# A change to a kernel

A Trainium2 kernel in raw Bass. Each change is traced through the code before it is run; then its result is given, and at the end why.

## The kernel

This version passes the check below. Parts that the changes do not touch are left out, as marked.

~~~python
import concourse.bass as bass
import numpy as np
from concourse import mybir
from contextlib import ExitStack
F32 = mybir.dt.float32
BF16 = mybir.dt.bfloat16
F32R = mybir.dt.float32r
ALU = mybir.AluOpType
ACT = mybir.ActivationFunctionType
AX = mybir.AxisListType.X
P = 128
NB, SEQ = 4, 256
QT = SEQ // P
TT_ = NB * QT
TOK = NB * SEQ
H = 16
DH0, DH1 = 64, 8
INNER = H * DH0
FF = 512
ADA = 576
AC = 96
OUT6 = 6 * P
MAGIC = 12582912.0
def columns(sizes):
    at, n = {}, 0
    for name, size in sizes:
        at[name] = (n, n + size)
        n += size
    return at, n
W0, W0N = columns([("mod", 768), ("qkv", 3 * INNER), ("out", INNER), ("w1", FF), ("w2", FF)])
W1, W1N = columns([("t1w1", P), ("t1w2", 2 * P), ("t2w1", P), ("t2w2", 2 * P), ("qkv", 3 * P), ("wo", P),
                   ("gate", FF), ("up", FF), ("down", FF)])
W2, W2N = columns([("wa0", P), ("wa1", 2 * ADA), ("wa3", OUT6), ("wa4", 6 * OUT6), ("wi", P), ("wf", P),
# ... lines 34 to 42 left out
QUANT = [("wa0", P * P), ("wa1", 2 * ADA * P), ("wa2", ADA * P), ("wa3", OUT6 * P), ("wa4", OUT6 * OUT6),
         ("wi", P * P), ("wf", P * P), ("wg", P * P), ("wo", P * P), ("wm1", 2 * FF * P), ("wm2", FF * P)]
QI = {name: n for n, (name, _) in enumerate(QUANT)}
TABLES = [("cos", QT * 2 * DH1), ("sin", QT * 2 * DH1), ("ident", P), ("blocks", P),
          ("sel", NB * P), ("inv_n", 11), ("pick", 4)]
def cond_seq_kernel(nc, x, w0, w1, w2, wa2, w3, col, row, adr, tab, out):
    ctx = ExitStack()
    with ctx:
        sems = {}
        def S(name):
            if name not in sems:
                sems[name] = ctx.enter_context(nc.semaphore(name))
            return sems[name]
        def sb(name, shape, dt=F32):
            return ctx.enter_context(nc.sbuf_tensor(name, shape, dt))
        w0s, w1s, w3s = sb("w0s", [P, W0N]), sb("w1s", [P, W1N]), sb("w3s", [P, W3N])
        w2s = sb("w2s", [P, W2N])
# ... lines 60 to 66 left out
        ones = sb("ones", [P, P])
        halves = sb("halves", [P, 8])
        def part(t, at, name, a=0, b=None):
            s, e = at[name]
            return t[:, s + a:(e if b is None else s + b)]
# ... lines 72 to 87 left out
        def views(area, *named):
            found, n = [], 0
            for shape in named:
                size = int(np.prod(shape))
                v = area[:, n:n + size]
                if len(shape) > 1:
                    names = "abc"[:len(shape)]
                    v = v.rearrange(f"p ({' '.join(names)}) -> p {' '.join(names)}",
                                    **{k: d for k, d in zip(names, shape)})
                found.append(v)
                n += size
            return found
# ... lines 100 to 103 left out
        wsum = sb("wsum", [P, len(QUANT)])
        wpart = sb("wpart", [P, 6])
        wclip = sb("wclip", [P, len(QUANT)])
        wscale = sb("wscale", [P, len(QUANT)])
# ... lines 108 to 114 left out
        with ExitStack() as ctx_area:
# ... lines 116 to 119 left out
            mrow = placed("mrow", [P, 2, SEQ], F32R)
        vtm = vpad[:, 16:].rearrange("p (t h d) -> p t h d", t=TT_, d=32)
        LAYER1_END = 8 * TOK + 16 + TT_ * H * 32 + 4 * P + 2 * SEQ
        AREA = H * SEQ + 8 * SEQ + QT * INNER + 3 * QT * SEQ + 2 * QT * SEQ + QT * INNER + 8 * SEQ
        area = sb("area", [P, AREA])
        areab = area[:, :].bitcast(BF16)
# ... lines 126 to 132 stand in the diff
        vs = vs.rearrange("p s (k d) -> p s k d", k=QT)
        pT, prob, more = (v.rearrange("p s (k q) -> p s k q", k=QT) for v in (pT, prob, more))
        prob = [prob[:, n] for n in range(4)] + [more[:, n] for n in range(2)]
        aT = aT.rearrange("p (c q) -> p c q", c=8)
        par, fT, fTm = views(area[:, :], (NB, OUT6), (TOK,), (TT_, P))
        U_AT = NB * OUT6 + TOK + TT_ * P
        u3, = views(area[:, U_AT:], (2, 3 * 4 * P))
        u3 = u3.rearrange("p h (j t d) -> p h j t d", j=3, t=4)
        hidn, = views(area[:, U_AT:], (TT_, FF))
        JUNK_AT = U_AT + TT_ * FF
        junk, qi, qiT, hq, hqT = views(areab[:, 2 * JUNK_AT:], (2, FF), (3, TT_, P), (3, TOK), (QT, FF), (2, 4, P))
        CTX_AT = JUNK_AT + (2 * FF + 2 * 3 * TOK + QT * FF + 2 * 4 * P) // 2
        ctx3, = views(area[:, CTX_AT:], (NB, P))
        NORMS_AT = CTX_AT + NB * P
        dev2, sq, top2, am2, qs = views(area[:, NORMS_AT:], (11, TT_), (11, TT_), (2, 12), (2, 12), (2, 12))
# ... lines 148 to 151 left out
        av = xT[:, :].rearrange("p (s n) -> p s n", s=2)
        qka = big[:, :].rearrange("p (s i t d) -> p s i t d", s=2, i=2, t=QT)
        junk1, = views(tb[:, 4:8, :].rearrange("p t d -> p (t d)").bitcast(BF16), (2, FF))
        aT1 = [tab_[:, 4 * n:4 * n + 4, :].rearrange("p t d -> p (t d)") for n in range(2)]
        a4 = w0s[0:NB, TOK + 512:TOK + 512 + 3 * 2 * ADA].rearrange("p (a n) -> p a n", a=3)
        params = adrs[:, 0:OUT6]
        w2q, wa2q = w2s[:, :].bitcast(BF16), wa2s[:, :].bitcast(BF16)
        l2q = w0s[:, :].bitcast(BF16)
        rounded_at = [tb[:, 3 * n:3 * n + 3, :].rearrange("p t d -> p (t d)") for n in range(2)]
        bank = [ctx.enter_context(nc.psum_tensor(f"bank{i}", [P, 512], F32)) for i in range(8)]
        bankb = [b[:, :].bitcast(BF16) for b in bank]
        block = ctx.enter_context(nc.Block())
# ... lines 164 to 169 left out
        DEVIATIONS = {"n1a": (1e-5, P), "n1b": (1e-5, P), "n2a": (1e-6, P), "h2": (1e-8, P), "oo": (1e-5, P),
# ... lines 171 to 174 left out
        NORMS = ["n0a", "n0b", "n1a", "n1b", "n3", "n3y"]
# ... lines 176 to 184 left out
        ADA_SHAPE = {"wa0": (1, P, P), "wa1": (1, P, 2 * ADA), "wa2": (6, AC, P), "wa3": (1, P, OUT6),
                     "wa4": (6, P, OUT6)}
        PAIRS = NB * H // 2
# ... lines 188 to 204 stand in the diff
            at = ch * {"wa0": P, "wa1": 2 * ADA, "wa2": P, "wa3": OUT6, "wa4": OUT6}[name] + lo
            width = P if name == "wa0" else 384
            t, base = (wa2q, 0) if name == "wa2" else (w2q, W2[name][0])
            start = 2 * (base + at // width * width) + at % width
            return t[:, start:start + hi - lo]
        def splits(width):
            return [(lo, min(lo + 384, width)) for lo in range(0, width, 384)]
# ... lines 212 to 243 left out
        def ring_free(entry):
# ... lines 245 to 247 left out
            kind, n, s = RING[k]
            if kind == "AP":
                return "ada_piece", ada_pieces(ADA_NAMES[n]) + s + 1
# ... lines 251 to 259 stand in the diff
            b, j = i // UNITS, i % UNITS
            if j < 4:
                return "a0_qv", 8 * b + j + 1
# ... lines 263 to 273 stand in the diff
            t = qka[:, b % 2, i].rearrange("p t (h r d) -> p (t h) r d", r=4, d=DH1)
            t = t[:, :, low::2, :] if i == 0 else t[:, :, 2 * low:2 * low + 2, :]
            return t.bitcast(dt) if dt is not F32 else t
# ... lines 277 to 281 left out
        def part_place(n):
            b, i, c = n // 4, n // 2 % 2, n % 2
            return (qaT, kaT)[i][:, 2 * c:2 * c + 2, b * SEQ:(b + 1) * SEQ]
# ... lines 285 to 289 left out
        def _(sp):
            sp.dma_start(cols[:, :], col).then_inc(S("col_in"), 16)
            sp.dma_start(xs[:, :, :], x.rearrange("(t p) d -> p t d", p=P)).then_inc(S("x_in"), 16)
            sp.dma_start(part(w0s, W0, "mod"), w0[:, 0:768]).then_inc(S("wmod_in"), 16)
            sp.dma_start(tabs[:, :], tab).then_inc(S("tab_in"), 16)
            for i in range(3):
                lo, hi = 768 + i * INNER, 768 + (i + 1) * INNER
                sp.dma_start(w0s[:, lo:hi], w0[:, lo:hi]).then_inc(S(("wq0_in", "wk0_in", "wv0_in")[i]), 16)
            sp.dma_start(rows[:, :], row[0, :].partition_broadcast(P)).then_inc(S("row_in"), 16)
            sp.dma_start(w0s[:, 768 + 3 * INNER:W0N], w0[:, 768 + 3 * INNER:W0N]).then_inc(S("w0_in"), 16)
            sp.dma_start(w1s[:, :], w1).then_inc(S("w1_in"), 16)
            sp.dma_start(w3s[:, :], w3).then_inc(S("w3_in"), 16)
            sp.dma_start(w2s[:, :], w2).then_inc(S("w2_in"), 16)
            sp.dma_start(wa2s[:, :], wa2).then_inc(S("w2_in"), 16)
            sp.dma_start(adrs[:, :], adr).then_inc(S("adr_in"), 16)
            for half in range(2):
                sp.wait_ge(S("result"), half + 1)
# ... lines 307 to 310 left out
        def _(pool):
            pool.memset(halves[:, :], -0.5).then_inc(S("const"), 1)
            pool.memset(ones[:, :], 1.0).then_inc(S("const"), 1)
            pool.memset(magic[:, 0:1], MAGIC).then_inc(S("magic"), 1)
            pool.memset(magic[:, 1:2], -MAGIC).then_inc(S("magic"), 1)
# ... lines 316 to 318 left out
            def normalised(p):
                pool.wait_ge(S("a0_rec"), p + 1)
                for n in (2 * p, 2 * p + 1):
                    pool.tensor_tensor(prob[n % SLOTS], prob[n % SLOTS],
                                       rrec0[:, n % 4, :].unsqueeze(2).to_broadcast([P, QT, SEQ]), ALU.mult
                                       ).then_inc(S("a0_nrm"), 1)
            def batch_rstd(b):
                pool.wait_ge(S("a0_variance"), b + 1)
# ... lines 327 to 333 stand in the diff
            pool.memset(vpad[:, :], 0.0).then_inc(S("v_zero"), 1)
# ... lines 335 to 340 stand in the diff
                    r = dev2[:, n, 4 * half:4 * half + 4]
                    if tag in STATS:
                        pool.wait_ge(S("stats"), nth(STATS, tag, half))
                        pool.tensor_scalar(r, mv[:, 4 * half:4 * half + 4, 1], eps, None, ALU.add
                                           ).then_inc(S("variance"), 1)
                    else:
                        pool.wait_ge(S("squared"), nth(SQUARED, tag, half))
                        pool.tensor_scalar(r, sq[:, n, 4 * half:4 * half + 4], 1.0 / width, eps, ALU.mult,
# ... lines 349 to 355 stand in the diff
                src, dst = part(w2s, W2, name), part(l2q, L2Q, name)
                pool.tensor_scalar(src, src, wscale[:, j:j + 1], MAGIC, ALU.mult, ALU.add).then_inc(S("wq_step"), 1)
                pool.wait_ge(S("wq_step"), steps[0] + 1)
                pool.tensor_scalar(src, src, MAGIC, 1.0, ALU.subtract, ALU.min).then_inc(S("wq_step"), 1)
                pool.wait_ge(S("wq_step"), steps[0] + 2)
                steps[0] += 2
                pool.tensor_scalar(dst, src, -1.0, None, ALU.max).then_inc(S("l2q"), 1)
            BEHIND = {"wa0": ("wi", "wf"), "wa1": ("wg", "wo"), "wa2": ("wm1",), "wa3": ("wm2",)}
            pool.wait_ge(S("x_ready"), 2)
            for c, (name, width) in enumerate(ADA_DEVIATIONS.items()):
                pool.wait_ge(S("ada_square"), c + 1)
                pool.tensor_scalar(a4s[:, 2:3], a4s[:, 2:3], 1.0 / width, 1e-6 if name == "wr" else 1e-8, ALU.mult,
# ... lines 368 to 372 left out
            deviation("n1b")
            for tag in list(DEVIATIONS)[2:]:
                if tag != "hh":
                    deviation(tag)
                else:
                    for t in range(TT_):
                        pool.wait_ge(S("m2_h"), t + 1)
                        pool.tensor_tensor(hidn[:, t, :], big[:, t * FF:(t + 1) * FF], part(rows, ROW, "nm2"),
                                           ALU.mult).then_inc(S("m2_hn"), 1)
# ... lines 382 to 384 left out
        def _(act):
            def acti(o, i, f, **kw):
                return nc.scalar.activation(o, i, f, **kw)
            act.wait_ge(S("col_in"), 16)
            acti(silu_c[:, :], part(cols, COL, "c"), ACT.Silu).then_inc(S("silu_c"), 1)
# ... lines 390 to 394 left out
            def squares(tag, half, src, into):
# ... lines 396 to 398 left out
                for t in half_of(half):
                    m = acti(into[:, half, (t % 4) * P:(t % 4 + 1) * P], src(t), ACT.Square,
# ... lines 401 to 405 left out
            def take_unit(i):
                b, j = i // UNITS, i % UNITS
                act.wait_ge(S("a0_unit"), i + 1)
                src = bank[unit_bank(i)][:, :]
                if j < 4:
                    acti(qT[:, b % 2, 2 * j:2 * j + 2, :], src.rearrange("p (c q) -> p c q", c=2), ACT.Copy,
                         scale=float(DH0) ** -0.5).then_inc(S("a0_qv"), 1)
                elif j >= 8:
                    u = j - 8
                    acti(vs[:, b % 2, u // 2, u % 2 * 512:(u % 2 + 1) * 512], src, ACT.Copy).then_inc(S("a0_qv"), 1)
            def exponents(n):
                act.wait_ge(S("a0_max"), n + 1)
                if n >= SLOTS:
                    act.wait_ge(S("a0_T"), n - SLOTS + 1)
                for q in range(QT):
# ... lines 421 to 432 stand in the diff
                src = wa2s[:, lo:lo + n] if name == "wa2" else part(w2s, W2, name, lo, lo + n)
                if u == 0:
                    act.wait_ge(S("magic"), 2)
                    act.wait_ge(S("wscale"), 1)
                if u >= 2:
                    act.wait_ge(S("wq"), u - 1)
                acti(rounded_at[u % 2][0:r, 0:n], src, ACT.Identity, scale=wscale[0:r, j:j + 1], bias=magic[0:r, 0:1]
                     ).then_inc(S("wq_round"), 1)
            def signs(u):
                name, lo, n = PIECES[u]
                r = AC if name == "wa2" else P
                act.wait_ge(S("wq_round"), u + 1)
                acti((wa2q if name == "wa2" else w2q)[:, 2 * (lo + (0 if name == "wa2" else W2[name][0])):][:, 0:n],
# ... lines 446 to 469 stand in the diff
                     bias=part(cols, COL, ("t1b1", "t2b1")[i])).then_inc(S("hid1"), 1)
            for half in range(2):
                modulated("n0b", half, lambda b: mod0[:, 4, b:b + 1], lambda b: mod0[:, 3, b:b + 1])
            for u in range(8):
                act.wait_ge(S("m0_hmm"), u + 1)
                j, half = u % 4, u // 4
                acti(big[:, j * TOK + half * 512:j * TOK + half * 512 + 512], bank[u][:, :], ACT.Gelu,
                     bias=part(cols, COL, "b1", j, j + 1)).then_inc(S("m0_h"), 1)
            act.wait_ge(S("x_ready"), 1)
            squares("n1a", 0, lambda t: xs[:, t, :], junk1)
            act.wait_ge(S("ada_cols"), 1)
            modulated("n1a", 0, lambda b: ada1[:, 0, b:b + 1], lambda b: ada1[:, 1, b:b + 1])
            act.wait_ge(S("x_ready"), 2)
            squares("n1a", 1, lambda t: xs[:, t, :], junk1)
            modulated("n1a", 1, lambda b: ada1[:, 0, b:b + 1], lambda b: ada1[:, 1, b:b + 1])
            def high_parts(b):
                for i, x_ in enumerate((ta, tb)):
                    if b >= 2:
                        act.wait_ge(S("a1_part"), 4 * (b - 2) + 2 * (i + 1))
                    acti(hi_of(b, i), x_[:, b * QT:(b + 1) * QT, :].rearrange("p t (h d) -> p (t h) d", d=DH1)
                         .unsqueeze(2).to_broadcast([P, QT * H, 2, DH1]), ACT.Copy).then_inc(S("a1_hi"), 1)
# ... lines 491 to 500 left out
            acti(SRC["wa0"], SRC["wa0"], ACT.Silu).then_inc(S("silu_row"), 1)
            def ada_square(name):
                n, width = list(ADA_DEVIATIONS).index(name), ADA_DEVIATIONS[name]
                acti(a4[:, 1, 0:width], SRC[name], ACT.Square, accum_out=a4s[:, 2:3]).then_inc(S("ada_square"), 1)
            def ada_result(name, s):
                act.wait_ge(S("ada_worth"), ADA_NAMES.index(name) + 1)
                lo, hi = splits(ADA_SHAPE[name][2])[s]
# ... lines 508 to 511 left out
            def weave(i):
                if i == WEAVE["wa2"] - 1:
                    act.wait_ge(S("ada_piece"), ada_pieces("wa2"))
                    acti(a4[:, 0, 0:ADA], a4[:, 2, 0:ADA], ACT.Silu).then_inc(S("silu_row"), 1)
# ... lines 516 to 531 left out
            def take_outputs(half):
                act.wait_ge(S("a1_aTmm"), half + 1)
                acti(aT1[half], (bank[6] if half else ring_bank("T", 0, 0))[:, :], ACT.Copy).then_inc(S("a1_aT"), 1)
# ... lines 535 to 537 left out
            def take_maxima(c):
# ... lines 539 to 541 left out
                acti(mrow[:, c % 2, :], ring_bank("M", c, 0)[:, 0:SEQ], ACT.Copy).then_inc(S("a1_M"), 1)
# ... lines 543 to 548 left out
            def take_values(b):
# ... lines 550 to 552 left out
                acti(av[:, b % 2, :], bank[7][:, :], ACT.Copy).then_inc(S("a1_av"), 1)
# ... lines 554 to 581 left out
            def turned(k):
                name, half = WHOLE[k]
                act.wait_ge(S("whole_T"), k + 1)
                acti(qiT[:, PLACE[name], half * 512:half * 512 + 512], bankb[6 + k % 2][:, 0:512],
                     ACT.Copy).then_inc(S("whole_Ts"), 1)
# ... lines 587 to 602 left out
            def forgets_T(half):
                act.wait_ge(S("h2_fT"), half + 1)
                acti(fT[:, half * 512:half * 512 + 512], bank[half][:, :], ACT.Copy).then_inc(S("h2_fTs"), 1)
# ... lines 606 to 641 left out
            def hidden_turned(t):
                act.wait_ge(S("m2_hqT"), t + 1)
                acti(hqT[:, t % 2, :, :], bankb[t % 2][:, 0:512], ACT.Copy).then_inc(S("m2_hqTs"), 1)
# ... lines 645 to 669 left out
            def exp_queries(half):
                act.wait_ge(S("l3_qsub"), half + 1)
                h4 = slice(4 * half, 4 * half + 4)
                acti(ta[:, h4, :], ta[:, h4, :], ACT.Exp).then_inc(S("l3_qexp"), 1)
            exp_queries(0)
            for half in range(2):
                act.wait_ge(S("l3_kT"), half + 1)
                acti(tb[:, 4 * half:4 * half + 4, :], two(half), ACT.Copy).then_inc(S("l3_kt"), 1)
            exp_queries(1)
            for half in range(2):
                act.wait_ge(S("l3_qT"), half + 1)
                acti(xT[:, half * 512:half * 512 + 512], bank[3 + half][:, :], ACT.Copy).then_inc(S("l3_q"), 1)
                act.wait_ge(S("l3_y"), half + 1)
                acti(ta[:, 4 * half:4 * half + 4, :], two(half), ACT.Copy).then_inc(S("l3_ys"), 1)
# ... lines 684 to 686 left out
        def _(pe):
            mm = nc.tensor.matmul
# ... lines 689 to 691 left out
            for j in range(6):
                m = mm(bank[0][:, 4 * j:4 * j + 4], part(w0s, W0, "mod", j * P, (j + 1) * P), silu_c[:, :],
# ... lines 694 to 696 left out
            for b in range(NB):
                for g in range(2):
                    o = (b % 2) * 2 * P + g * P
                    m = mm(bank[1 + b // 2][:, o:o + P], silu_rep[:, b, :],
                           part(w0s, W0, "mod", (3 * g + 2) * P, (3 * g + 3) * P), start=True, stop=True)
# ... lines 702 to 711 left out
            def unit(i):
                b, j = i // UNITS, i % UNITS
                if i < 8:
                    pe.wait_ge(S("xT"), (1, 1, 2, 4)[i % 4])
                else:
# ... lines 717 to 724 stand in the diff
                    for cc in range(2):
                        at = (j // 4) * INNER + (2 * (j % 4) + cc) * P
                        m = mm(to[:, cc * SEQ:(cc + 1) * SEQ], part(w0s, W0, "qkv", at, at + P), rhs,
                               start=True, stop=True)
                else:
                    pe.wait_ge(S("wv0_in"), 16)
                    u = j - 8
                    m = mm(to[:, :], xT[:, b * SEQ + u // 2 * P:b * SEQ + (u // 2 + 1) * P],
                           part(w0s, W0, "qkv", 2 * INNER + u % 2 * 512, 2 * INNER + (u % 2 + 1) * 512),
                           start=True, stop=True)
                m.then_inc(S("a0_unit"), 1)
            def pair_scores(p):
                b, c = p // 8, p % 8
                pe.wait_ge(S("a0_qv"), 8 * b + c // 2 + 1)
                pe.wait_ge(S("a0_k"), 4 * b + c // 2 + 1)
                if p >= 2:
                    pe.wait_ge(S("a0_exp"), 2 * p - 2)
                for q in range(QT):
                    for a in range(2):
                        r = slice(a * DH0, (a + 1) * DH0)
                        m = mm(bank[(2 * p + a) % 4][:, q * SEQ:(q + 1) * SEQ], qT[r, b % 2, c, q * P:(q + 1) * P],
                               kT[r, b % 2, c, :], start=True, stop=True)
                        if q == QT - 1:
                            m.then_inc(S("a0_S"), 1)
            def turn0(n):
                pe.wait_ge(S("a0_nrm"), n + 1)
                if n < 4:
                    pe.wait_ge(S("a0_k"), 4)
                if n >= 2:
                    pe.wait_ge(S("a0_pT"), n - 1)
                for k in range(QT):
                    for q in range(QT):
                        m = nc.tensor.transpose(bank[4 + n % 2][:, k * SEQ + q * P:k * SEQ + (q + 1) * P],
# ... lines 758 to 811 stand in the diff
                       start=True, stop=True)
            m.then_inc(S("t_mm"), 1)
            pe.wait_ge(S("hid1"), 2)
            for i in range(2):
                for half in range(2):
                    m = mm(bank[4][:, 8 * i + 4 * half:8 * i + 4 * half + 4],
# ... lines 818 to 820 left out
            for half in range(2):
                m = mm(bank[4][:, 16 + 4 * half:20 + 4 * half], part(w3s, W3, "emb", half * P, (half + 1) * P),
                       silu_c[:, :], start=True, stop=True)
            m.then_inc(S("cond_mm"), 1)
            pe.wait_ge(S("a0_y"), NB)
            normed_T("n0b", 0)
            normed_T("n0b", 1)
            def down_half(tag, w, at, name, half, to, ready):
                pe.wait_ge(S(ready[0]), ready[1])
                for t in half_of(half):
                    for j in range(4):
                        m = mm(two(to)[:, t % 4, :], big[:, j * TOK + t * P:j * TOK + (t + 1) * P],
# ... lines 833 to 857 left out
            for n in range(4 * NB):
# ... lines 859 to 862 left out
                for g in range(2):
                    for t in range(QT):
                        m = nc.tensor.transpose(bank[6 + n % 2][:, g * SEQ + t * P:g * SEQ + (t + 1) * P],
# ... lines 866 to 868 left out
            def ring_enter(*entry):
                before = ring_free(entry)
                if before:
                    pe.wait_ge(S(before[0]), before[1])
# ... lines 873 to 879 left out
                                            ident[0:NB, 0:NB])
                m.then_inc(S("ada_qT"), 1)
# ... lines 882 to 888 stand in the diff
                    m = mm(to[0:NB, 0:hi - lo], a4T[0:r, ch, :], ada_weight(name, ch, lo, hi),
                           start=(ch == 0), stop=(ch == n - 1))
# ... lines 891 to 904 left out
            def outputs(half):
                pe.wait_ge(S("a1_aT"), half + 1)
                to = bank[5] if half else ring_enter("O", 0, 0)
                for t in half_of(half):
                    m = mm(to[:, (t % 4) * P:(t % 4 + 1) * P], aT1[half][:, (t % 4) * P:(t % 4 + 1) * P],
# ... lines 910 to 1135 left out
        def _(dve):
# ... lines 1137 to 1156 left out
            def wait_dev(tag, half):
                dve.wait_ge(S("deviation"), nth(DEVIATIONS, tag, half))
# ... lines 1159 to 1201 left out
            def worths(tag, half, at, n, weight, step):
# ... lines 1203 to 1210 left out
                V.scalar_tensor_tensor(a, a, 1.0 / 127.0, wclip[:, QI[weight]:QI[weight] + n].unsqueeze(2)
                                       .to_broadcast([P, n, 4]), ALU.mult, ALU.mult).then_inc(S("l2_scale"), 1)
# ... lines 1213 to 1260 left out
                V.tensor_reduce(nmax[:, c % 2, :, h % 8], ring_bank("S", n, 0)[:, :].rearrange("p (q k) -> p q k", q=QT),
                                AX, ALU.max, negate=True).then_inc(S("a1_max"), 1)
            def maxima(c):
# ... lines 1264 to 1266 left out
                src = nmax[:, c % 2].rearrange("p q (g r) -> p q r g", r=4)
# ... lines 1268 to 1272 left out
                link(V.tensor_copy(column(0).bitcast(F32R), src))
                tt(column(1), src, column(0), ALU.subtract).then_inc(S("a1_hl"), 1)
            def normalise(b):
# ... lines 1276 to 1278 left out
                src = ring_bank("F", b, 0)[:, :].rearrange("p (q h e) -> p q h e", q=QT, e=16)
                link(V.reciprocal(rrec[:, :, :], src[:, :, :, DH1]))
                tt(att1[:, b * QT:(b + 1) * QT, :].rearrange("p q (h d) -> p q h d", d=DH1), src[:, :, :, 0:DH1],
                   rrec[:, :, :].unsqueeze(3).to_broadcast([P, QT, H, DH1])).then_inc(S("a1_norm"), 1)
            def take_keys(i):
                b, j = i // UNITS, i % UNITS
                if 4 <= j < 8:
                    dve.wait_ge(S("a0_unit"), i + 1)
                    V.tensor_copy(kT[:, b % 2, 2 * (j - 4):2 * (j - 4) + 2, :].rearrange("p c k -> p (c k)"),
                                  bank[unit_bank(i)][:, :]).then_inc(S("a0_k"), 1)
            def top0(n):
                dve.wait_ge(S("a0_S"), n + 1)
                V.tensor_reduce(nmax0[:, n % 4, :], bank[n % 4][:, :].rearrange("p (q k) -> p q k", q=QT), AX,
                                ALU.max, negate=True).then_inc(S("a0_max"), 1)
# ... lines 1293 to 1299 stand in the diff
                if p >= 2:
# ... lines 1301 to 1310 stand in the diff
                link(tt(xb, xb, yb[:, :, :], ALU.add))
                for q in range(QT):
                    m = V.bn_stats(bns[:, q, :], xs[:, b * QT + q, :])
                link(m)
                for q in range(QT):
                    m = V.bn_aggr(mv[:, q, :], bns[:, q, :])
                link(m)
                ts(rstd[:, 0:QT], mv[:, 0:QT, 1], 1e-5, None, ALU.add).then_inc(S("a0_variance"), 1)
            def batch_normed(b):
                dve.wait_ge(S("a0_rstd"), b + 1)
                for q in range(QT):
                    t = b * QT + q
                    m = ts(xn[:, t, :], xs[:, t, :], mv[:, q, 0:1], rstd[:, q:q + 1], ALU.subtract, ALU.mult)
                m.then_inc(S("a0_normed"), 1)
            def weight_sum(k):
                name = SUMS[k]
                if k == 0:
                    dve.wait_ge(S("w2_in"), 32)
                if name == "wa4":
                    after(sums_made[0])
                    V.tensor_reduce(wsum[:, QI[name]:QI[name] + 1], wpart[:, :], AX, ALU.add).then_inc(S("wsum"), 1)
                elif name.startswith("wa4_"):
                    ch = int(name[4:])
                    m = V.tensor_reduce(wpart[:, ch:ch + 1], part(w2s, W2, "wa4", ch * OUT6, (ch + 1) * OUT6), AX,
                                        ALU.add, apply_absolute_value=True)
                    if ch == 5:
                        sums_made[0] = mark(m)
                elif name == "wi":
                    V.tensor_reduce(wsum[:, QI["wi"]:QI["wo"] + 1],
                                    part(w2s, W2, "wi", 0, 4 * P).rearrange("p (w d) -> p w d", d=P), AX, ALU.add,
                                    apply_absolute_value=True)
                else:
                    r, src = (AC, wa2s[:, :]) if name == "wa2" else (P, part(w2s, W2, name))
                    V.tensor_reduce(wsum[0:r, QI[name]:QI[name] + 1], src, AX, ALU.add, apply_absolute_value=True)
            sums_made = [0]
            scales_made = [0]
            def weight_scales(k):
                if k == 0:
                    dve.wait_ge(S("wsum_out"), 1)
                    scales_made[0] = mark(tt(wclip[:, :], wclip[:, :], part(tabs, TAB, "inv_n")))
                elif k == 1:
                    after(scales_made[0])
                    scales_made[0] = mark(ts(wclip[:, :], wclip[:, :], 1e-5, None, ALU.max))
# ... lines 1354 to 1392 stand in the diff
            dve.wait_ge(S("cond_mm"), 1)
            link(tt(ada1[:, 0:2, :], bank[4][:, 0:8].rearrange("p (j b) -> p j b", b=NB),
                    part(cols, COL, "t1b2").unsqueeze(2).to_broadcast([P, 2, NB]), ALU.add))
            link(tt(ada1[:, 2:4, :], bank[4][:, 8:16].rearrange("p (j b) -> p j b", b=NB),
                    part(cols, COL, "t2b2").unsqueeze(2).to_broadcast([P, 2, NB]), ALU.add))
            for i, w in ((0, "wn1"), (2, "wn2")):
                link(ts(ada1[:, i, :], ada1[:, i, :], 1.0, part(cols, COL, w), ALU.add, ALU.mult))
# ... lines 1400 to 1402 left out
            link(V.scalar_tensor_tensor(emb3[:, 1, :], emb3[:, 0, :], part(cols, COL, "snb"), emb3[:, 1, :],
                                        ALU.mult, ALU.add))
            ts(emb3[:, 0, :], emb3[:, 0, :], part(cols, COL, "sng"), None, ALU.mult).then_inc(S("ada_cols"), 1)
# ... lines 1406 to 1414 left out
            rms_norm("n1a", 0)
# ... lines 1416 to 1456 left out
            def weave(i):
                for n, name in enumerate(ADA_NAMES):
# ... lines 1459 to 1465 left out
                    if s == USE:
# ... lines 1467 to 1469 left out
                        V.scalar_tensor_tensor(row, SRC[name], a4s[:, 2:3], part(adrs, ADR, "na" + name[2]),
                                               ALU.mult, ALU.mult).then_inc(S("ada_row"), 1)
# ... lines 1472 to 1478 left out
                    if s == SCALE:
                        dve.wait_ge(S("ada_worth"), n + 1)
                        ts(row, row, a4s[:, 4:5], MAGIC, ALU.mult, ALU.add).then_inc(S("ada_row"), 1)
                    if s == CLIP:
                        dve.wait_ge(S("ada_row"), 3 * n + 2)
                        ts(row, row, MAGIC + 127.0, MAGIC - 128.0, ALU.min, ALU.max).then_inc(S("ada_row"), 1)
                    if s == TAKE:
                        dve.wait_ge(S("ada_qT"), n + 1)
                        ts(a4T[0:r, 0:chs, :], ring_bank("AT", n, 0)[0:r, 0:4 * chs].rearrange("p (c b) -> p c b", b=NB), MAGIC, None,
                           ALU.subtract).then_inc(S("ada_qTs"), 1)
# ... lines 1489 to 1497 left out
                if i == WEAVE["wr"] + USE:
                    dve.wait_ge(S("ada_rstd"), 5)
                    V.scalar_tensor_tensor(SRC["wa4"], SRC["wr"], a4s[:, 2:3], part(adrs, ADR, "wr"), ALU.mult,
                                           ALU.mult).then_inc(S("ada_src"), 1)
                    dve.wait_ge(S("ada_src"), 3)
            def attention_out(half):
                dve.wait_ge(S("a1_ymm"), half + 1)
                h4 = slice(4 * half, 4 * half + 4)
                src = (bank[5] if half else ring_bank("O", 0, 0))[:, :].rearrange("p (t d) -> p t d", d=P)
# ... lines 1507 to 1564 left out
            for half in range(2):
# ... lines 1566 to 1571 left out
                for b in (2 * half, 2 * half + 1):
                    V.tensor_tensor_scan(xT[:, b * SEQ:(b + 1) * SEQ], fT[:, b * SEQ:(b + 1) * SEQ],
                                         bank[2 + half][:, (b % 2) * SEQ:(b % 2 + 1) * SEQ], 0.0,
                                         ALU.mult, ALU.add).then_inc(S("h2_scan"), 1)
# ... lines 1576 to 1607 left out
            def hidden(t):
                dve.wait_ge(S("m2_silu"), t + 1)
                hid = big[:, t * FF:(t + 1) * FF]
                V.scalar_tensor_tensor(hid, bank[2 * (t % 2) + 3][:, :], am2[:, t // 4, 0, t % 4:t % 4 + 1], hid,
                                       ALU.mult, ALU.mult).then_inc(S("m2_h"), 1)
            def hidden_whole(t):
# ... lines 1614 to 1623 left out
                ts(hq[:, t % 2, :], o, MAGIC, MAGIC, ALU.add, ALU.subtract).then_inc(S("m2_hq"), 1)
# ... lines 1625 to 1662 left out
            for half in range(2):
                hs = heads_of(half)
                for t in half_of(half):
                    dve.wait_ge(S("l3_qv"), t // 2 * 2 + 2)
                    src = bank[2 + t // 2][:, (t % 2) * 2 * P:(t % 2 + 1) * 2 * P]
# ... lines 1668 to 1672 left out
                tt(qh[:, hs, :], qh[:, hs, :], by_head(qmx[:, hs]), ALU.subtract).then_inc(S("l3_qsub"), 1)
            for half in range(2):
# ... lines 1675 to 1682 left out
                for b in (2 * half, 2 * half + 1):
                    V.scalar_tensor_tensor(ctx3[:, b, :], two(2 + 3 * half)[:, b, :], ks[:, b:b + 1], part(tabs, TAB, "blocks"),
                                           ALU.mult, ALU.mult).then_inc(S("l3_ctx"), 1)
# ... lines 1686 to 1691 left out
            for half in range(2):
# ... lines 1693 to 1696 left out
                tt(ta[:, h4, :], ta[:, h4, :], xs[:, h4, :], ALU.add).then_inc(S("result"), 1)
def shape_tables():
    at, n = columns(TABLES)
# ... lines 1700 to 1756 left out
~~~

## The check

Each version is built for the chip and then run in the instruction-level simulator with its race detector on. The run must end, and the outputs must be finite and agree with the reference within bounds. A version can fail by a data race, a semaphore race, a deadlock, NaN or inf, wrong values, a read of memory that it has not written, or a refusal by the build. The simulator fills memory that was never written with NaN and refuses most reads of bytes that still belong to an earlier tile.

## Change 1, to the kernel above

~~~diff
--- before.py
+++ after.py
@@ -126,7 +126,7 @@
         qk, turned = views(area[:, LAYER1_END:], (2, 2 * P), (2 * P,))
         mcol, = views(w0s[:, TOK:], (2, QT * P))
         mcol = mcol.rearrange("p s (q c) -> p s q c", q=QT)
-        qT, kT, vs, pT = views(area[:, :], (2, 8 * SEQ), (2, 8 * SEQ), (2, QT * INNER), (4, QT * SEQ))
+        qT, kT, vs, pT, piece = views(area[:, :], (2, 8 * SEQ), (2, 8 * SEQ), (2, QT * INNER), (4, QT * SEQ), (3 * P,))
         prob, aT = views(big[:, :], (4, QT * SEQ), (8 * SEQ,))
         more, = views(ta.rearrange("p t d -> p (t d)"), (2, QT * SEQ))
         qT, kT = (v.rearrange("p s (c k) -> p s c k", c=8) for v in (qT, kT))
@@ -188,17 +188,17 @@
         PIECES = [("wa0", 0, P)] + [(name, lo, 384) for name, width in
                                     (("wa1", 2 * ADA), ("wa2", 6 * P), ("wa3", OUT6), ("wa4", 6 * OUT6))
                                     for lo in range(0, width, 384)]
-        SUM_STEP = 5
+        SUM_STEP = 2
         SUMS = ["wa0", "wa1", "wa2", "wa3", "wa4_0", "wa4_1", "wa4_2", "wa4_3", "wa4_4", "wa4_5", "wi", "wm1", "wm2",
                 "wa4"]
-        TOTAL_STEP = SUM_STEP + len(SUMS) // 2
-        DOUBLE = 6
+        TOTAL_STEP = SUM_STEP + (len(SUMS) + 2) // 3
+        QUADS = PAIRS // 2
+        QUANT_STEP = TOTAL_STEP + 1
+        ACT_PIECES = 10
         L2Q, _ = columns([(name, dict(QUANT)[name] // P) for name in ("wi", "wf", "wg", "wo", "wm1", "wm2")])
-        def pieces_of(s):
-            k = s - TOTAL_STEP - 2
-            if k < 0:
-                return []
-            return [u for u in ([2 * k, 2 * k + 1] if k < DOUBLE else [k + DOUBLE]) if u < len(PIECES)]
+        def piece_of(d):
+            u = d - QUANT_STEP
+            return u if 0 <= u < ACT_PIECES else None
         def pieces_to(name):
             return max(u for u, (n, _, _) in enumerate(PIECES) if n == name) + 1
         def ada_weight(name, ch, lo, hi):
@@ -251,9 +251,8 @@
             return {"S": ("a1_max", n + 1), "M": ("a1_M", n + 1), "F": ("a1_norm", n + 1), "T": ("a1_aT", n + 1),
                     "O": ("x_ready", 3 + n), "AT": ("ada_qTs", n + 1)}[kind]
         UNITS = 12
-        UNIT_STEP = [(0, 1), (2, 3), (4, 5), (), (6, 7), (8, 9), (10,), (11,)]
         SLOTS = 6
-        TURN_LAG, VALUE_LAG = 2, 3
+        VALUE_LAG = 2
         def unit_bank(i):
             return 4 + i % 4 if i < 8 else 7
         def unit_taken(i):
@@ -263,11 +262,10 @@
             if j < 8:
                 return "a0_k", 4 * b + j - 3
             return "a0_qv", 8 * b + j - 3
-        def step_units(s):
-            b, j = s // 8 + 1, s % 8
-            if s < 8:
-                return [8 + 2 * s, 9 + 2 * s]
-            return [b * UNITS + u for u in UNIT_STEP[j]] if b < NB else []
+        def step_units(d):
+            return [i for i in range(8 + 3 * d, 11 + 3 * d) if i < NB * UNITS]
+        AFTER_RESULT = {26: 1, 38: 2}
+        AFTER_TOTAL = 8 + 3 * TOTAL_STEP
         def ada_pieces(name):
             return sum(len(splits(ADA_SHAPE[n][2])) for n in ADA_NAMES[:ADA_NAMES.index(name)])
         def parts_of(b, i, low, dt):
@@ -327,7 +325,7 @@
                 pool.tensor_tensor(rstd[:, 0:QT], rstd[:, 0:QT], halves[:, 0:QT], ALU.pow).then_inc(S("a0_rstd"), 1)
             for p in range(PAIRS):
                 normalised(p)
-                if p % 8 == 2 and p > 8:
+                if p % 8 == 5 and p > 8:
                     batch_rstd(p // 8 - 1)
             batch_rstd(NB - 1)
             pool.wait_ge(S("a0_normed"), NB)
@@ -335,6 +333,24 @@
             pool.memset(mcol[:, :, :, :], 0.0).then_inc(S("m_zero"), 1)
             pool.wait_ge(S("v_zero"), 1)
             pool.memset(vtm[:, :, :, DH1:DH1 + 1], 1.0).then_inc(S("v_zero"), 1)
+            def pool_piece(u):
+                name, lo, n = PIECES[u]
+                j, k = QI[name], 2 * (u - ACT_PIECES)
+                src = part(w2s, W2, name, lo, lo + n)
+                if k == 0:
+                    pool.wait_ge(S("wscale"), 1)
+                else:
+                    pool.wait_ge(S("wq_pool"), u - ACT_PIECES)
+                pool.tensor_scalar(piece[:, 0:n], src, wscale[:, j:j + 1], MAGIC, ALU.mult, ALU.add
+                                   ).then_inc(S("wp_step"), 1)
+                pool.wait_ge(S("wp_step"), k + 1)
+                pool.tensor_scalar(piece[:, 0:n], piece[:, 0:n], MAGIC, 1.0, ALU.subtract, ALU.min
+                                   ).then_inc(S("wp_step"), 1)
+                pool.wait_ge(S("wp_step"), k + 2)
+                pool.tensor_scalar(w2q[:, 2 * (W2[name][0] + lo):][:, 0:n], piece[:, 0:n], -1.0, None, ALU.max
+                                   ).then_inc(S("wq_pool"), 1)
+            for u in range(ACT_PIECES, ACT_PIECES + 4):
+                pool_piece(u)
             def deviation(tag, which=(0, 1)):
                 n, (eps, width) = dev_index(tag), DEVIATIONS[tag]
                 for half in which:
@@ -349,7 +365,11 @@
                                            ALU.add).then_inc(S("variance"), 1)
                     pool.wait_ge(S("variance"), nth(DEVIATIONS, tag, half))
                     pool.tensor_tensor(r, r, halves[:, 0:4], ALU.pow).then_inc(S("deviation"), 1)
-            deviation("n1a")
+            deviation("n1a", (0,))
+            pool_piece(ACT_PIECES + 4)
+            deviation("n1a", (1,))
+            for u in range(ACT_PIECES + 5, len(PIECES)):
+                pool_piece(u)
             steps = [0]
             def whole_weights(name):
                 j = QI[name]
@@ -421,12 +441,11 @@
                     e = acti(prob[n % SLOTS][:, q, :], bank[n % 4][:, q * SEQ:(q + 1) * SEQ], ACT.Exp,
                              bias=nmax0[:, n % 4, q:q + 1], accum_out=rsum0[:, n % 4, q:q + 1])
                 e.then_inc(S("a0_exp"), 1)
-            def take_outputs0(p):
-                act.wait_ge(S("a0_PV"), p + 1)
-                if p == TOTAL_STEP - VALUE_LAG:
-                    act.wait_ge(S("wsum_mm"), 1)
-                    acti(wclip[:, :], bank[6][:, SEQ:SEQ + len(QUANT)], ACT.Copy).then_inc(S("wsum_out"), 1)
-                acti(aT[:, p % 8, :], bank[6][:, 0:SEQ], ACT.Copy).then_inc(S("a0_aT"), 1)
+            def take_outputs0(e):
+                act.wait_ge(S("a0_PV"), e + 1)
+                c = 2 * (e % 4)
+                acti(aT[:, c:c + 2, :], bank[6][:, :].rearrange("p (c q) -> p c q", c=2), ACT.Copy
+                     ).then_inc(S("a0_aT"), 1)
             def rounds(u):
                 name, lo, n = PIECES[u]
                 j, r = QI[name], AC if name == "wa2" else P
@@ -446,24 +465,32 @@
                      rounded_at[u % 2][0:r, 0:n], ACT.Sign, bias=magic[0:r, 1:2]).then_inc(S("wq"), 1)
             for u in range(4):
                 take_unit(u)
-            for s in range(PAIRS + VALUE_LAG):
-                units = step_units(s)
+            for d in range(QUADS + VALUE_LAG):
+                units, u = step_units(d), piece_of(d)
+                if d == TOTAL_STEP:
+                    act.wait_ge(S("wsum_mm"), 1)
+                    acti(wclip[:, :], bank[7][:, 0:len(QUANT)], ACT.Copy).then_inc(S("wsum_out"), 1)
+                if d < QUADS:
+                    exponents(4 * d)
+                    exponents(4 * d + 1)
+                if u is not None and d >= QUADS:
+                    rounds(u)
+                if d >= VALUE_LAG:
+                    take_outputs0(d - VALUE_LAG)
                 for i in units[0:1]:
                     take_unit(i)
-                if s < PAIRS:
-                    exponents(2 * s)
-                for u in pieces_of(s):
-                    rounds(u)
+                if d < QUADS:
+                    exponents(4 * d + 2)
                 for i in units[1:2]:
                     take_unit(i)
-                if s < PAIRS:
-                    exponents(2 * s + 1)
-                for u in pieces_of(s):
-                    signs(u)
+                if u is not None and d < QUADS:
+                    rounds(u)
+                if d < QUADS:
+                    exponents(4 * d + 3)
                 for i in units[2:]:
                     take_unit(i)
-                if s >= VALUE_LAG:
-                    take_outputs0(s - VALUE_LAG)
+                if u is not None:
+                    signs(u)
             act.wait_ge(S("t_mm"), 1)
             for i in range(2):
                 acti(hid1[:, i, :], bank[3][:, 4 * i:4 * i + 4], ACT.Silu,
@@ -717,8 +744,10 @@
                     pe.wait_ge(S("xT"), b + 1)
                 if i >= 4:
                     pe.wait_ge(S(unit_taken(i - 4 if i < 8 else i - 1)[0]), unit_taken(i - 4 if i < 8 else i - 1)[1])
-                if j == 6 and b >= 2:
-                    pe.wait_ge(S("a0_y"), b - 1)
+                if i in AFTER_RESULT:
+                    pe.wait_ge(S("a0_y"), AFTER_RESULT[i])
+                if i == AFTER_TOTAL:
+                    pe.wait_ge(S("wsum_out"), 1)
                 to, rhs = bank[unit_bank(i)], xT[:, b * SEQ:(b + 1) * SEQ]
                 if j < 8:
                     pe.wait_ge(S("wq0_in" if j < 4 else "wk0_in"), 16)
@@ -758,54 +787,66 @@
                                                 prob[n % SLOTS][:, q, k * P:(k + 1) * P], ident)
                 m.then_inc(S("a0_T"), 1)
             def pair_values(p):
-                b, c = p // 8, p % 8
+                b, c, at = p // 8, p % 8, p % 2 * SEQ
                 pe.wait_ge(S("a0_pT"), 2 * p + 2)
                 pe.wait_ge(S("a0_qv"), 8 * b + 8)
-                if p >= 1:
-                    pe.wait_ge(S("a0_aT"), p)
+                if p >= 2:
+                    pe.wait_ge(S("a0_aT"), p // 2)
                 for k in range(QT):
                     for a in range(2):
-                        m = mm(bank[6][a * DH0:(a + 1) * DH0, 0:SEQ],
+                        m = mm(bank[6][a * DH0:(a + 1) * DH0, at:at + SEQ],
                                vs[:, b % 2, k, c * P + a * DH0:c * P + (a + 1) * DH0],
                                pT[:, (2 * p + a) % 4, k, :], start=(k == 0), stop=(k == QT - 1))
-                m.then_inc(S("a0_PV"), 1)
-                if p == TOTAL_STEP - VALUE_LAG:
-                    pe.wait_ge(S("wsum"), 1)
-                    mm(bank[6][:, SEQ:SEQ + len(QUANT)], ones[:, :], wsum[:, :], start=True, stop=True
-                       ).then_inc(S("wsum_mm"), 1)
-            def result(b):
-                pe.wait_ge(S("w0_in"), 16)
-                pe.wait_ge(S("a0_aT"), 8 * b + 8)
-                if b:
-                    pe.wait_ge(S("a0_y"), b)
-                before = min((b + 2) * UNITS + 5, NB * UNITS - 1)
-                pe.wait_ge(S(unit_taken(before)[0]), unit_taken(before)[1])
+                if p % 2:
+                    m.then_inc(S("a0_PV"), 1)
+            def weight_total():
+                pe.wait_ge(S(unit_taken(AFTER_TOTAL - 1)[0]), unit_taken(AFTER_TOTAL - 1)[1])
+                pe.wait_ge(S("wsum"), 1)
+                mm(bank[7][:, 0:len(QUANT)], ones[:, :], wsum[:, :], start=True, stop=True).then_inc(S("wsum_mm"), 1)
+            def result(b, chunks_=range(8)):
+                pe.wait_ge(S("a0_aT"), 4 * b + (chunks_[-1] + 1) // 2)
+                if chunks_[0] == 0:
+                    pe.wait_ge(S("w0_in"), 16)
+                    before = min(8 + 3 * (4 * b + 5) + 2, NB * UNITS - 1)
+                    pe.wait_ge(S(unit_taken(before)[0]), unit_taken(before)[1])
+                    if b:
+                        pe.wait_ge(S("a0_y"), b)
                 for q in range(QT):
-                    for c in range(8):
+                    for c in chunks_:
                         m = mm(bank[7][:, q * P:(q + 1) * P], aT[:, c, q * P:(q + 1) * P],
-                               part(w0s, W0, "out", c * P, (c + 1) * P), start=(c == 0), stop=(c == 7))
-                m.then_inc(S("a0_ymm"), 1)
+                               part(w0s, W0, "out", c * P, (c + 1) * P), start=(c == 0 and q == 0), stop=(c == 7),
+                               skip_group_check=True)
+                if chunks_[-1] == 7:
+                    m.then_inc(S("a0_ymm"), 1)
             for i in range(8):
                 unit(i)
-            for s in range(PAIRS + VALUE_LAG + 1):
-                units = step_units(s)
-                turned_pair = s - TURN_LAG if TURN_LAG <= s < PAIRS + TURN_LAG else None
-                if s < PAIRS:
-                    pair_scores(s)
+            for d in range(QUADS + VALUE_LAG):
+                units = step_units(d)
+                if d < QUADS:
+                    pair_scores(2 * d)
+                    pair_scores(2 * d + 1)
+                if d == TOTAL_STEP:
+                    weight_total()
+                if d >= VALUE_LAG:
+                    pair_values(2 * (d - VALUE_LAG))
+                    pair_values(2 * (d - VALUE_LAG) + 1)
                 for i in units[0:1]:
                     unit(i)
-                if turned_pair is not None:
-                    turn0(2 * turned_pair)
+                if 1 <= d <= QUADS:
+                    turn0(4 * d - 4)
+                    turn0(4 * d - 3)
                 for i in units[1:2]:
                     unit(i)
-                if turned_pair is not None:
-                    turn0(2 * turned_pair + 1)
+                if 1 <= d <= QUADS:
+                    turn0(4 * d - 2)
+                    turn0(4 * d - 1)
                 for i in units[2:]:
                     unit(i)
-                if s % 8 == VALUE_LAG and s > 8:
-                    result(s // 8 - 1)
-                if VALUE_LAG <= s < PAIRS + VALUE_LAG:
-                    pair_values(s - VALUE_LAG)
+                if d % 4 == 1 and 5 <= d < QUADS:
+                    result(d // 4 - 1)
+                if d == QUADS:
+                    result(NB - 1, range(6))
+            result(NB - 1, range(6, 8))
             pe.wait_ge(S("w1_in"), 16)
             for i in range(2):
                 m = mm(bank[3][:, 4 * i:4 * i + 4], part(w1s, W1, ("t1w1", "t2w1")[i]), part(cols, COL, "c"),
@@ -882,7 +923,9 @@
             def ada_product(name, s):
                 n, r, width = ADA_SHAPE[name]
                 pe.wait_ge(S("ada_qTs"), ADA_NAMES.index(name) + 1)
-                pe.wait_ge(S("wq"), pieces_to(name))
+                pe.wait_ge(S("wq"), min(pieces_to(name), ACT_PIECES))
+                if pieces_to(name) > ACT_PIECES:
+                    pe.wait_ge(S("wq_pool"), pieces_to(name) - ACT_PIECES)
                 lo, hi = splits(width)[s]
                 to = ring_enter("AP", ADA_NAMES.index(name), s)
                 for ch in range(n):
@@ -1293,7 +1336,7 @@
             def take0(n):
                 dve.wait_ge(S("a0_T"), n + 1)
                 if n >= 4:
-                    dve.wait_ge(S("a0_PV"), n // 2 - 1)
+                    dve.wait_ge(S("a0_PV"), n // 4)
                 V.tensor_copy(pT[:, n % 4].rearrange("p k q -> p (k q)"), bank[4 + n % 2][:, :]).then_inc(S("a0_pT"), 1)
             def worth0(p):
                 dve.wait_ge(S("a0_exp"), 2 * p + 2)
@@ -1301,10 +1344,11 @@
                     dve.wait_ge(S("a0_nrm"), 2 * p - 2)
                 at = 2 * p % 4
                 V.reciprocal(rrec0[:, at:at + 2, :], rsum0[:, at:at + 2, :]).then_inc(S("a0_rec"), 1)
-            def batch_out(b):
+            def batch_taken(b):
                 dve.wait_ge(S("a0_ymm"), b + 1)
                 tt(yb[:, :, :], bank[7][:, 0:QT * P].rearrange("p (q d) -> p q d", q=QT),
                    row_bc(part(rows, ROW, "b_out"), QT), ALU.add).then_inc(S("a0_y"), 1)
+            def batch_out(b):
                 dve.wait_ge(S("a0_y"), b + 1)
                 link(tt(yb[:, :, :], yb[:, :, :], row_bc(gates[:, b, 0, :], QT)))
                 xb = xs[:, b * QT:(b + 1) * QT, :]
@@ -1354,39 +1398,44 @@
                 else:
                     after(scales_made[0])
                     V.reciprocal(wscale[:, :], wclip[:, :]).then_inc(S("wscale"), 1)
-            def prepared(s, at):
-                if SUM_STEP <= s < TOTAL_STEP and at < 2:
-                    weight_sum(2 * (s - SUM_STEP) + at)
-                if s == TOTAL_STEP + 1:
+            def prepared(d, at):
+                if SUM_STEP <= d < TOTAL_STEP and 3 * (d - SUM_STEP) + at < len(SUMS):
+                    weight_sum(3 * (d - SUM_STEP) + at)
+                if d == TOTAL_STEP:
                     weight_scales(at)
             for i in range(4, 8):
                 take_keys(i)
-            for s in range(PAIRS + VALUE_LAG + 1):
-                units = step_units(s)
-                turned_pair = s - TURN_LAG if TURN_LAG <= s < PAIRS + TURN_LAG else None
-                if s < PAIRS:
-                    top0(2 * s)
-                if 1 <= s <= PAIRS:
-                    worth0(s - 1)
-                prepared(s, 0)
+            for d in range(QUADS + VALUE_LAG):
+                units = step_units(d)
+                if 1 <= d <= QUADS:
+                    worth0(2 * d - 1)
+                if d < QUADS:
+                    for n in range(4 * d, 4 * d + 4):
+                        top0(n)
+                if d % 4 == 3 and d > 4:
+                    batch_normed(d // 4 - 1)
                 for i in units[0:1]:
                     take_keys(i)
-                if s < PAIRS:
-                    top0(2 * s + 1)
-                if turned_pair is not None:
-                    take0(2 * turned_pair)
-                prepared(s, 1)
+                if d < QUADS:
+                    worth0(2 * d)
+                prepared(d, 0)
+                if 1 <= d <= QUADS:
+                    take0(4 * d - 4)
+                    take0(4 * d - 3)
+                prepared(d, 1)
                 for i in units[1:2]:
                     take_keys(i)
-                if turned_pair is not None:
-                    take0(2 * turned_pair + 1)
-                prepared(s, 2)
+                if 1 <= d <= QUADS:
+                    take0(4 * d - 2)
+                    take0(4 * d - 1)
                 for i in units[2:]:
                     take_keys(i)
-                if s % 8 == VALUE_LAG and s > 8:
-                    batch_out(s // 8 - 1)
-                if s % 8 == VALUE_LAG + 1 and s > 8:
-                    batch_normed(s // 8 - 1)
+                if d % 4 == 2 and d > 4:
+                    batch_out(d // 4 - 1)
+                prepared(d, 2)
+                if d % 4 == 1 and d > 4:
+                    batch_taken(d // 4 - 1)
+            batch_out(NB - 1)
             batch_normed(NB - 1)
             dve.wait_ge(S("a0_normed"), NB)
             dve.sem_inc(S("normed"), 2)
~~~

### Trace

1. The diff, hunk by hunk.
 - Views: `piece`, 3*P fp32 columns of `area` after `pT`.
 - Constants: SUM_STEP 2, TOTAL_STEP 2+16//3 = 7, QUADS 32, QUANT_STEP 8, ACT_PIECES 10, VALUE_LAG 2; `step_units` now three per step; AFTER_RESULT {26:1, 38:2}; AFTER_TOTAL 8+21 = 29.
 - Pool: `batch_rstd` at p%8==5; `pool_piece` for pieces 10 and up, semaphores `wp_step` and `wq_pool`.
 - Act: `take_outputs0` takes a whole bank 6; new step loop; `wclip` read from bank 7.
 - PE: `unit` waits, `pair_values` into halves of bank 6, `weight_total` in bank 7, `result` split, new loop, `ada_product` waits.
 - DVE: `take0` wait, `batch_taken` split off, new loop.

2. Sizes. PAIRS = 4*16//2 = 32, so there are 64 heads. With `pair_scores(p)`: b = p//8, p up to 31, heads n = 2p+a up to 63. QUADS = PAIRS//2 = 16, correcting step 1's 32. Loop d runs 0..17. Scores 2d, 2d+1 up to pair 31; heads 4d..4d+3 up to 63. `pair_values` for d = 2..17 covers pairs 0..31. Units: 8+3d up to 47; d = 13 gives 47 only (8+39 = 47). All 48 units are covered.

3. Are units ready for scores? Pair p of batch b needs `a0_qv` ≥ 8b+c//2+1. Batch 1 starts at pair 8, d = 4. Units 12..23 are in d = 1 (11,12,13), 2 (14,15,16), 3 (17,18,19), 4 (20,21,22), 5 (23). Batch 1 query units 12..15 and key units 16..19 finish in d = 3. Values 20..23 end at d = 5; pair 8 values run at d = 6. Batch 2: units 24..31 span d = 5..7 (29,30,31), scores at d = 8. Values 32..35 end at d = 9 (35), used at d = 10. Batch 3: 36..43 end at d = 11 (41,42,43), scores at d = 12; values 44..47 end at d = 13, used d = 14. Batch 0 values 8..11: d = 0 and d = 1; used d = 2. All precede use.

4. Are `qT`, `kT`, `vs` slots overwritten early? Batch 2 queries (unit 24, d = 5) overwrite slot 0 last read by pair 7's scores at d = 3. On PE, unit 24 follows those scores in d = 5, and ACT's take waits `a0_unit`, whose increment is a later matmul; matmuls complete in program order by the Trainium skill's TensorE page. `vs` slot 0 for batch 2, units 32..35 (d = 8, 9): pair 7 values at d = 5. Ordered likewise.

5. Bank 7: units 8 and up, `result` and `weight_total`. Unit i waits for unit i-1's take. `result(b)` at d = 5, 9, 13 for b = 0, 1, 2 after the step's units; `before` = 8+3(4b+5)+2 = 25, 37, 47. Units at d = 5 are 23, 24, 25: agrees. d = 9: 35, 36, 37: agrees. The next unit, 26, has AFTER_RESULT 1: `a0_y` ≥ 1; unit 38 needs 2. After result 2, d = 13's unit 47 is the last, and result 3 waits `a0_y` 3. `batch_taken` on DVE sits at d = 5, 9, 13, end of step. Result 3 at d = 16 gives d%4 = 0; DVE's `batch_taken(d//4-1)` at d = 17: index 3. Good; d = 5 gives 0.

6. Result waits. `result(0)` at d = 5 needs `a0_aT` ≥ 0+(7+1)//2 = 4, so outputs e = 0..3, taken by ACT at d = 2..5. ACT at d = 5 runs `take_outputs0(3)` early in the step. `result(3, range(6))` waits 12+(5+1)//2 = 15, e = 14, taken at d = 16; PE `pair_values` for 28, 29 at d = 16 precede. The tail waits 16. aT reuse: e = 4 at d = 6 overwrites chunks 0, 1 that result(0) reads at PE d = 5; ACT waits `a0_PV` ≥ 5, a matmul issued at d = 6 after result(0). Closed by program order.

7. Bank 7 groups. `start=(c == 0 and q == 0)`: the first matmul clears all bits in the bank (128 partitions); q = 1, c = 0 finds clear bits and overwrites. For the full result, q = 0 runs c 0..7 then q = 1. For the split: q0 c0..5, q1 c0..5, then q0 c6, 7 and q1. Bits stay set; they add. The old code's start at q = 1 would have cleared q = 0's bits here, and the change avoids that. `stop=(c==7)` only is passed with `skip_group_check=True`. Between halves, d = 17 issues only `pair_values` into bank 6.

8. Bank 6. Pair p odd uses columns 256..511, even 0..255. `start=(k == 0)` per half: p even, then p odd. Order per pair: k0 a0, k0 a1 (different quadrants), k1 a0, k1 a1. The even pair finishes before the odd pair's start clears bits; data stays. `p >= 2: a0_aT ≥ p//2`: pair 2 and 3 need 1. `take_outputs0(0)` reads whole bank after both. Good. `a0_PV` counts per quad: DVE `take0(n)`, n ≥ 4, waits n//4: n = 4 needs 1, i.e. pairs 0, 1 done, heads 0..3. pT slot n%4, good. But pair_values for pairs 0, 1 run at PE d = 2 before turn0 4..7 at d = 2. DVE's take0(4) at d = 2. No cycle.

9. pair_values at PE d = 2 need `a0_pT` 2p+2 = 4: take0(3) on DVE at d = 1. turn0(4d-4+..) on PE waits `a0_nrm` and `a0_pT` ≥ n-1.

10. Cycle test at middle d. PE scores 2d, needing `a0_exp` ≥ 2p-2 = 4d-2: heads through 4d-3; pair 2d+1 needs 4d: all of step d-1. ACT `exponents(4d)` needs `a0_max` and, for n ≥ 6, `a0_T` ≥ n-5. At d, n = 4d+3 needs `a0_T` 4d-2, turns through 4d-3, on PE at d before second unit slot. n = 4d+1 needs 4d-4, turns of d-1. n = 4d+2 needs 4d-3: turn0(4d-4), PE step d. turn0(4d-4) needs `a0_nrm` 4d-3, pair 2d-2, needing `a0_rec` 2d-1: `worth0(2d-2)` on DVE at step d-1. turn0(4d-2) needs pair 2d-1: `worth0(2d-1)` at DVE step d start; it waits `a0_exp` 4d. Fine.
 DVE `worth0(2d)` at step d waits `a0_exp` 4d+2, heads 4d, 4d+1 before ACT's units[0] take; and `a0_nrm` 4d-2. nrm of head 4d-3 is pair 2d-2: ready. DVE's top0(4d..4d+3) at step start need PE scores 2d, 2d+1: pair 2d+1 needs exp through 4d-1, ACT step d-1. nmax0 slots n%4: top0(4d) overwrites the bias of head 4d-4, read before worth0(2d-1)'s wait. Good.
 rsum0 slots: exponents(4d) writes slot 0 that worth0(2d-2) read; `a0_max` 4d+1 from top0, after it in DVE order. exponents(4d+2) overwrites slots read by worth0(2d-1), before top0(4d). Good; increments arrive in DVE order.

11. ACT at d: unit order. ACT units[0] comes after take_outputs0(d-2), PE's unit after pair_values: consistent. DVE units[0] before worth0(2d): unit i = 8+3d waits unit i-1's take, at step d-1's end. units[1] on PE waits units[0]'s take, after exponents(4d+1), which needs only d-1 turns. PE turn0(4d-4) precedes units[1]; DVE take0(4d-4), take0(4d-3) before units[1]. turn0(4d-3) needs `a0_pT` 4d-4. Fine. units[2] follows exponents(4d+3) on ACT, which needs turns through 4d-3. Fine.

12. Weight total at d = 7: units are 29, 30, 31. `weight_total` waits unit 28's take and `wsum` 1, from `wa4` (k = 13): 3(d-2)+at = 13 → d = 5+... (13 = 9+... 3*3=9, 3*4 = 12, d = 6, at = 1). k reaches 13 in d = 6. ACT d = 7 copies bank 7 first, before exponents; unit 29 waits `wsum_out`. PE `weight_total` follows scores 14, 15, which need exp through 27. Fine. weight_scales(0..2) at DVE d = 7 wait `wsum_out`. at = 2 in d = 7 is reached. `wsum` on `wa2` writes 96 rows only; presumably a left-out initialisation covers the rest, unchanged.
 Does `wsum`'s final increment cover earlier reduces? One DVE queue with strict FIFO; unchanged form.

13. ACT pieces: u = d-8, d = 8..17: ten pieces 0..9, `wscale` after d = 7. PIECES: wa0 1, wa1 3, wa2 2, wa3 2, wa4 12: 20. Pieces 0..7 are wa0..wa3, 8, 9 are wa4 columns 0..767. `rounded_at` in tb: same buffers. For d < 16, rounds then signs in one step; u ≥ 2 waits `wq` u-1. At d ≥ 16 `rounds` early, signs at end. Good. rounds waits `wq` so in-place 2-byte writes into w2s: start 2*(lo+W2), n bf16 fill the first half of that piece's bytes; only that piece.

14. Pool pieces 10..19: scratch `piece`, source w2s; destination the same piece's own bytes after the reads. First step waits `wp_step` 2k+1: k = 2(u-10) and two increments per piece. Third step waits. Next piece waits `wq_pool`. Is `piece` free? It lies in `area` after pT: 8192... qT 4096, kT 4096, vs 4096, pT 2048 = 14336..14720 columns.

15. What else holds those columns? LAYER1_END = 8192+16+8*16*32 (4096)+512+512 = 13328. `qk` is 512 columns at 13328..13840, `turned` 256 to 14096. The layer 1 regions through `placed` end at 13328. AREA = 4096+2048+2048+1536+1024+2048+2048 = 14848, so `piece` ends at 14720 ≤ 14848, inside. Layer 2: U_AT = 3072+1024+1024 = 5120; JUNK_AT 5120+4096 = 9216; CTX_AT = 9216+(1024+3072*... )/2: junk 2*512, qi 3*1024, qiT 3*1024, hq 1024, hqT 1024 = 9216 halves, 4608 → 13824; ctx3 512 → 14336; NORMS_AT = 14336. dev2 is 11*8 = 88 columns: 14336..14424; sq 88, top2 24, am2 24, qs 24: to 14584.

16. So `piece` (14336..14720) is the very place of `dev2`, `sq`. Does use overlap in time? `deviation("n1a",(0,))` writes `r = dev2[:, n, 0:4]` after pool pieces 10..13; then `pool_piece(14)` writes piece[:, 0:384] over dev2; then deviation half 1, then pieces 15..19 overwrite dev2's n1a entries. The consumers of dev2 n1a half 0 are DVE's `rms_norm("n1a", 0)` via `wait_dev`, waiting `deviation`. Nothing in `pool_piece` waits for those consumers. Also `sq`: n1a squares from ACT (`squares("n1a", 0, ...)`, accumulating into an unseen destination, presumably sq[:, n, ...] as read by Pool) are written after `x_ready` 1; Pool pieces 10..13 run before and wait only `wscale` and own semaphores.

17. Is dev2 here really NORMS_AT's? `views(area[:, NORMS_AT:], (11, TT_), ...)` with `r = dev2[:, n, 4*half:...]`. Lines 148–151 are left out and could rebind dev2, but DEVIATIONS with 11 tags and `dev_index` fit it. STATS tags: n1a might use mv; the squares call for "n1a" puts it in SQUARED, so sq is read too.
 Index n for n1a: 0 or so, columns within 88; all of dev2 and sq sit inside the 384.

18. Follow it. Pool queue: deviation n1a half 0 ends with `pow` into r incrementing `deviation`; the next instruction is `pool_piece(14)`'s first tensor_scalar, waiting `wq_pool` 4, already met. It writes 384 columns covering r. DVE reads r after `deviation`. No order: a write after read that nothing guards. Likewise ACT's squares half 1 write sq columns 14424+ while `pool_piece(14)` writes there; nothing orders them. Even ordered by luck, dev2 would hold ±1-type weight values.
 Pool's wait on `squared` from ACT for half 1 comes only after `pool_piece(14)`, which proceeds without it, so the overlap is possible.

19. The remaining place: `ada_product` waits `wq` min(pieces_to,10) and `wq_pool`: wa4's pieces_to is 20, giving 10 each. Sound. `batch_rstd` at p%8 = 5: p = 13 serves b = 0; DVE `batch_out(0)` at d = 6, and `batch_normed(0)` at d = 7 waits `a0_rstd`. Pool normalised(13) needs worth0(13) at DVE d = 7, which precedes batch_normed(0) in that step. `d%4==3`, d = 7: worth0(13) first. No cycle.

20. Weighing: schedule, banks, counts and waits all close. The fault is that `piece` shares bytes with `dev2` and `sq`, and Pool overwrites them between deviation's increment and DVE's read with no wait. The race detector should meet this as unordered accesses on one SBUF range before any value is compared. The remaining doubt is lines 148–151 and the unseen body of `rms_norm`. The forecast is a data race.

Verdict before the run: it fails with a data race (chance of passing: 12 in 100).

### Result

The version failed with a data race.

~~~text
RaceCondition: Single-core race (core 0)
WRITE(area) without proper synchronization with prior op WRITE(area) which is Pool instruction #91, but this WRITE is only synchronized with Pool instructions through #78.
Prior Instruction I-208 :  PL TensorScalarPtr wait:S[wq_pool]>=3 out=[dt.float32@area_set+14336:[[14848, 128], [1, 384]]] in=[dt.float32@w2s_set+3968:[[8704, 128], [1, 384]], dt.float32@wscale_set+4:[[11, 128], [1, 1]], 12582912] op0=AluOpType.mult reverse0=False op1=AluOpType.add reverse1=False apply_transpose=False is_tensor_scalar_addr=False is_scalar_tensor_tensor=False is_tensor_tensor_scan=False negate_second_output=False  update:S[wp_step]++1
Current Instruction I-845 : ACT Activation wait:S[x_ready]>=1 out=[dt.bfloat16@tab__set+3072:[[4096, 128], [1, 128]], dt.float32@area_set+14424:[[14848, 128], [1, 1]]] in=[dt.float32@xs_set:[[1024, 128], [1, 128]], 0, 1, 0] func=ActivationFunctionType.Square 
~~~

## Trying a fix

Step 16 found it: Pool's I-208, piece 13 (`wq_pool` >= 3), writes 384 columns from 14336; Act's I-845, only synchronised through Pool #78, writes 14424, the first column of `sq`. The scratch needs other bytes: spent halves of `wa4` pieces 8 and 9, after `wq` 10.

~~~diff
--- before.py
+++ after.py
@@ -127,5 +127,5 @@
         mcol, = views(w0s[:, TOK:], (2, QT * P))
         mcol = mcol.rearrange("p s (q c) -> p s q c", q=QT)
-        qT, kT, vs, pT, piece = views(area[:, :], (2, 8 * SEQ), (2, 8 * SEQ), (2, QT * INNER), (4, QT * SEQ), (3 * P,))
+        qT, kT, vs, pT = views(area[:, :], (2, 8 * SEQ), (2, 8 * SEQ), (2, QT * INNER), (4, QT * SEQ))
         prob, aT = views(big[:, :], (4, QT * SEQ), (8 * SEQ,))
         more, = views(ta.rearrange("p t d -> p (t d)"), (2, QT * SEQ))
@@ -337,16 +337,20 @@
                 name, lo, n = PIECES[u]
                 j, k = QI[name], 2 * (u - ACT_PIECES)
-                src = part(w2s, W2, name, lo, lo + n)
+                src = part(w2s, W2, name, lo, lo + n).rearrange("p (a k) -> p a k", a=2)
+                at = 2 * (W2[name][0] + lo)
+                dst = w2q[:, at:at + n].rearrange("p (a k) -> p a k", a=2)
+                piece = part(w2s, W2, "wa4", 0, 768).rearrange("p (a k) -> p a k", a=2)[:, :, 192:384]
                 if k == 0:
                     pool.wait_ge(S("wscale"), 1)
+                    pool.wait_ge(S("wq"), ACT_PIECES)
                 else:
                     pool.wait_ge(S("wq_pool"), u - ACT_PIECES)
-                pool.tensor_scalar(piece[:, 0:n], src, wscale[:, j:j + 1], MAGIC, ALU.mult, ALU.add
+                pool.tensor_scalar(piece, src, wscale[:, j:j + 1], MAGIC, ALU.mult, ALU.add
                                    ).then_inc(S("wp_step"), 1)
                 pool.wait_ge(S("wp_step"), k + 1)
-                pool.tensor_scalar(piece[:, 0:n], piece[:, 0:n], MAGIC, 1.0, ALU.subtract, ALU.min
+                pool.tensor_scalar(piece, piece, MAGIC, 1.0, ALU.subtract, ALU.min
                                    ).then_inc(S("wp_step"), 1)
                 pool.wait_ge(S("wp_step"), k + 2)
-                pool.tensor_scalar(w2q[:, 2 * (W2[name][0] + lo):][:, 0:n], piece[:, 0:n], -1.0, None, ALU.max
+                pool.tensor_scalar(dst, piece, -1.0, None, ALU.max
                                    ).then_inc(S("wq_pool"), 1)
             for u in range(ACT_PIECES, ACT_PIECES + 4):
~~~

After `wq` 10 Act has read pieces 8 and 9, whose bf16 results fill only the first 192 of each 384 columns. The other halves hold 384 values, and `wa4` products wait for `wq_pool` 10. No space is added, and Act's ten pieces need none of Pool's. The remaining risks are the three-dimensional views and a fault in the left-out lines that this race hid; a pass is likely. Chance of passing: 83 in 100.

The patched version passed the check.

The run confirms the cure: the scratch no longer shares bytes with `sq` or `dev2`, and the check passed; the patched version was not run on a chip. Pool's share of the pieces stays. Of the added wait little is left: `a0_normed` already requires Act's last `take_outputs0`, which Act runs after `rounds(9)`, so at most `signs(9)` remains to wait for, and that instruction writes no column of the scratch. No run tested that wait alone, so its need is not proven.

## Why change 1 failed

The message decides the case: two writes by different engines to the same bytes need an order, made by waits directly or through another engine, and Act's write is ordered only after Pool's instructions through #78. No printed line makes ACT wait for `wq_pool` before the half-0 square.

Before the change no wait was needed there: `pT` ended exactly where `NORMS_AT` begins, and the rounding of `PIECES` used `rounded_at` in `tb`.

A chip can be harmed too (not run): the Trainium skill's architecture page calls unsynchronised concurrent access to the same memory a real hazard. Even in queue order, `pool_piece(14)` overwrites `dev2` right after `deviation("n1a", (0,))`, with no wait for a reader on DVE (the body of `rms_norm` is left out).

The trace in hindsight. The forecast of the trace was right, by the real cause. Steps 15 and 16 decided it. The reported pair is the one that step 16 ends on, a Pool piece from 10..13 against the half-0 square; steps 18 and 20 stress a later overwrite of `dev2`, which no run shows.

Step 1's "QUADS 32" is false: 16, as step 2 corrects. Step 14's "First step waits `wp_step` 2k+1" is false: the first waits `wq_pool` (or `wscale` for piece 10), and the second waits `wp_step` ≥ k+1, 7 for piece 13. In the patched version piece 10 also waits for `wq`.

Step 16's "presumably sq" and step 17's guess at the index were settled by the address in the message, which is `sq` at n = 0. Step 12's `wa2` initialisation rested on left-out lines.

To carry over. When a change adds a scratch view to an area shared by several phases, add up its columns against every other view of that area, and check that waits, direct or through other engines, or explicit drains order the uses of the scratch and of each overlapping view one way or the other wherever one of them writes, and that no value still to be read is overwritten.
